# A change to a kernel

A Trainium2 kernel in raw Bass. Each change is traced through the code before it is run; then its result is given, and at the end why.

## The inputs

From the reference program:

~~~python
kernel_name = 'mk_seq_postln_d2_jaxref_r4_6f1f05'
~~~

The reference program's inputs, by name, type and shape:

~~~text
L0_attn_x: float32 [1, 2048, 512]
L0_attn_Wq: float32 [512, 512]
L0_attn_Wk: float32 [512, 512]
L0_attn_Wv: float32 [512, 512]
L0_attn_Wo: float32 [512, 512]
L0_attn_lq1: float32 [16]
L0_attn_lk1: float32 [16]
L0_attn_lq2: float32 [16]
L0_attn_lk2: float32 [16]
L0_ffn_G: float32 [512, 8]
L0_ffn_gate_w: float32 [8, 64, 512]
L0_ffn_up_w: float32 [8, 64, 512]
L0_ffn_down_w: float32 [8, 512, 64]
L0_ffn_lora_A: float32 [8, 16, 512]
L0_ffn_lora_B: float32 [8, 512, 16]
L1_attn_W_in: float32 [8512, 512]
L1_attn_conv_w: float32 [4352, 1, 4]
L1_attn_conv_b: float32 [4352]
L1_attn_dt_bias: float32 [64]
L1_attn_A_log: float32 [64]
L1_attn_D_param: float32 [64]
L1_attn_norm_w: float32 [4096]
L1_attn_W_out: float32 [512, 4096]
L1_ffn_w_gate: int8 [512, 2048]
L1_ffn_w_up: int8 [512, 2048]
L1_ffn_w_down: int8 [2048, 512]
L1_ffn_s_gate: float32 [2048]
L1_ffn_s_up: float32 [2048]
L1_ffn_s_down: float32 [512]
~~~

## The kernel

This version passes the check below. Parts that the changes do not touch are left out, as marked.

~~~python
import math
from contextlib import ExitStack
import concourse.bass as bass
from concourse import mybir
F32 = mybir.dt.float32
F32R = mybir.dt.float32r
BF16 = mybir.dt.bfloat16
ALU = mybir.AluOpType
ACT = mybir.ActivationFunctionType
AX = mybir.AxisListType
ds = bass.ds
P = 128
T = 2048
E = 512
TT = T // P
EK = E // P
CHUNK = 512
NCH = T // CHUNK
LN_EPS = 1e-5
NEG = -3.0e38
HD = 16
PAIRS = 16
VD = 2 * HD
LAMBDA_INIT = 0.8 - 0.6 * math.exp(-0.3 * 12)
def constants(nc, g):
    made = g.sem("constants_made")
    with nc.Block() as block:
        @block.gpsimd
        def _(pool):
            pool.memset(g.ident[:, :], 0.0).then_inc(made, 1)
            pool.memset(g.identb[:, :], 0.0).then_inc(made, 1)
            pool.memset(g.causal[:, :], 0.0).then_inc(made, 1)
            pool.memset(g.causalT[:, :], 0.0).then_inc(made, 1)
            pool.wait_ge(made, 4)
            for m in (g.ident, g.identb):
                pool.affine_select(out=m[:, :], in_=m[:, :], compare_op=ALU.not_equal, fill=1.0, base=0,
                                   pattern=[[-1, P]], channel_multiplier=1).then_inc(made, 1)
            pool.affine_select(out=g.causal[:, :], in_=g.causal[:, :], compare_op=ALU.is_ge, fill=NEG, base=0,
                               pattern=[[-1, P]], channel_multiplier=1).then_inc(made, 1)
            pool.affine_select(out=g.causalT[:, :], in_=g.causalT[:, :], compare_op=ALU.is_ge, fill=NEG, base=0,
                               pattern=[[1, P]], channel_multiplier=-1).then_inc(made, 1)
# ... lines 42 to 47 left out
def qkv(nc, g, xT, Wq, Wk, Wv, QD, KD):
    with ExitStack() as ctx:
        sb = lambda name, shape, dt=F32: ctx.enter_context(nc.sbuf_tensor(name, shape, dt))
# ... lines 51 to 57 left out
        ps = [ctx.enter_context(nc.psum_tensor(f"qkv_ps{i}", [P, CHUNK], F32)) for i in range(8)]
# ... lines 59 to 62 left out
        prod, high, low = g.sem("qk_prod"), g.sem("qk_high"), g.sem("qk_low")
        out = [g.sem(f"qk_out{i}") for i in range(NS)]
        v_prod, v_done = g.sem("v_prod"), g.sem("v_done")
        outs = [(w, m, c) for c in range(NCH) for w in range(2) for m in range(EK)]
        with nc.Block() as block:
            @block.sync
            def _(sp):
                def load_x(c):
                    src = xT[:, c * CHUNK:(c + 1) * CHUNK].rearrange("(k p) n -> p k n", p=P)
                    sp.dma_start(xraw[:, c % 2, :, :], src).then_inc(x_in[c % 2], 16)
                for w, W in enumerate((Wq, Wk, Wv)):
# ... lines 74 to 76 left out
                for c in range(2, NCH):
                    sp.wait_ge(x_low, c - 1)
                    load_x(c)
                for n, (w, m, c) in enumerate(outs):
                    sp.wait_ge(low, n + 1)
                    for part, s in enumerate((sh, sl)):
                        sp.dma_start((QD, KD)[w][part, m * P:(m + 1) * P, c * CHUNK:(c + 1) * CHUNK],
# ... lines 84 to 87 left out
            def _(act):
                def x_part(c):
                    act.wait_ge(x_in[c % 2], 16 * (c // 2 + 1))
                    act.activation(g.xh[:, :, c * CHUNK:(c + 1) * CHUNK], xraw[:, c % 2, :, :], ACT.Copy).then_inc(x_high, 1)
                for w in range(3):
                    act.wait_ge(w_in[w], 16)
                    act.activation(wh[w][:, :, :], wraw[w][:, :, :], ACT.Copy).then_inc(w_high, 1)
                    if w < 2:
                        x_part(w)
                for n, (w, m, c) in enumerate(outs):
# ... lines 98 to 102 left out
                    act.activation(sh[:, n % NS, :], ps[n % 8][:, :], ACT.Copy,
                                   scale=(HD ** -0.5, 1.0)[w]).then_inc(high, 1)
                for i in range(TT):
                    act.wait_ge(v_prod, i + 1)
                    act.activation(g.V[:, i, :], ps[i % 8][:, :], ACT.Copy).then_inc(v_done, 1)
            @block.vector
            def _(dve):
                def x_rest(c):
                    at = slice(c * CHUNK, (c + 1) * CHUNK)
                    dve.wait_ge(x_high, c + 1)
                    dve.tensor_tensor(g.xl[:, :, at], xraw[:, c % 2, :, :], g.xh[:, :, at].bitcast(F32),
# ... lines 114 to 120 left out
                for n, (w, m, c) in enumerate(outs):
                    if n in (4, 8):
                        x_rest(n // 4 + 1)
                    dve.wait_ge(high, n + 1)
                    dve.scalar_tensor_tensor(out=sl[:, n % NS, :], in0=ps[n % 8][:, :], scalar=(HD ** -0.5, 1.0)[w],
                                             in1=sh[:, n % NS, :].bitcast(F32), op0=ALU.mult,
                                             op1=ALU.subtract).then_inc(low, 1)
            @block.tensor
            def _(pe):
                for n, (w, m, c) in enumerate(outs):
                    pe.wait_ge(w_low, w + 1)
                    pe.wait_ge(x_low, c + 1)
                    if n >= 8:
                        pe.wait_ge(low, n - 7)
                    for k in range(EK):
                        mm = product3(pe, ps[n % 8][:, :],
                                      (wh[w][:, k, m * P:(m + 1) * P], wl[w][:, k, m * P:(m + 1) * P]),
                                      (g.xh[:, k, c * CHUNK:(c + 1) * CHUNK], g.xl[:, k, c * CHUNK:(c + 1) * CHUNK]),
                                      start=(k == 0), stop=(k == EK - 1))
                    mm.then_inc(prod, 1)
                pe.wait_ge(w_low, 3)
                for i in range(TT):
                    if i < 8:
                        pe.wait_ge(low, len(outs) - 7 + i)
                    else:
                        pe.wait_ge(v_done, i - 7)
                    for k in range(EK):
                        mm = product3(pe, ps[i % 8][:, :],
                                      (g.xh[:, k, i * P:(i + 1) * P], g.xl[:, k, i * P:(i + 1) * P]),
# ... lines 150 to 179 stand in the diff
        mT = sb("neg_max_turned", [P, P], F32R)
        rL = sb("inv_sums", [P, 4, 2])
        r2 = sb("weight2", [P, 4])
        o1, o2 = sb("out1", [P, 4, VD]), sb("out2", [P, 4, VD])
# ... lines 184 to 208 stand in the diff
                    sp.dma_start(QS[b][64 * s + PARTS + k:64 * s + PARTS + k + 1, :].bitcast(F32),
                                 mT[at:at + TT, :].bitcast(F32)).then_inc(max_in[b], 16)
        with nc.Block() as block:
            @block.gpsimd
# ... lines 213 to 378 stand in the diff
                dve.wait_ge(lam, 2)
                for n in range(2):
                    dve.tensor_reduce(le[:, n:n + 1], lp[:, n, :], AX.X, ALU.add).then_inc(lam_sum, 1)
                dve.wait_ge(lam_exp, 1)
                dve.tensor_tensor(le[:, 0:1], le[:, 3:4], le[:, 2:3], ALU.subtract).then_inc(lam, 1)
                dve.wait_ge(lam, 3)
# ... lines 385 to 408 stand in the diff
        self.items = items
        self.w_in = [g.sem(f"sw_{what}_in{b}") for b in range(2)]
        self.w_high, self.w_low = g.sem(f"sw_{what}_high"), g.sem(f"sw_{what}_low")
    def load_all(self, sp):
        for n, (src, raw, hi, lo) in enumerate(self.items):
            if n >= 2:
                sp.wait_ge(self.w_low, n - 1)
            sp.dma_start(raw, src).then_inc(self.w_in[n % 2], 16)
    def high(self, act, n):
        src, raw, hi, lo = self.items[n]
        act.wait_ge(self.w_in[n % 2], 16 * (n // 2 + 1))
        act.activation(hi, raw, ACT.Copy).then_inc(self.w_high, 1)
    def low(self, dve, n):
        src, raw, hi, lo = self.items[n]
        dve.wait_ge(self.w_high, n + 1)
        dve.tensor_tensor(lo, raw, hi.bitcast(F32), ALU.subtract).then_inc(self.w_low, 1)
def rms_norm(nc, g, A):
    with ExitStack() as ctx:
        sb = lambda name, shape, dt=F32: ctx.enter_context(nc.sbuf_tensor(name, shape, dt))
        sq = sb("rn_sq", [P, 2, E])
        ms = sb("rn_ms", [P, TT, PAIRS])
        squared, summed = g.sem("rn_squared"), g.sem("rn_summed")
        biased, rooted, inverted, scaled = g.sem("rn_biased"), g.sem("rn_rooted"), g.sem("rn_inv"), g.sem("rn_scaled")
        with nc.Block() as block:
            @block.scalar
            def _(act):
                for i in range(TT):
                    if i >= 2:
                        act.wait_ge(summed, i - 1)
                    act.activation(sq[:, i % 2, :], A[:, i, :], ACT.Square).then_inc(squared, 1)
# ... lines 439 to 441 left out
            def _(dve):
                for i in range(TT):
                    dve.wait_ge(squared, i + 1)
                    dve.tensor_reduce(ms[:, i, :], sq[:, i % 2, :].rearrange("p (h d) -> p h d", d=VD), AX.X,
                                      ALU.add).then_inc(summed, 1)
                dve.wait_ge(summed, TT)
                c = 1.0 - LAMBDA_INIT
                dve.tensor_scalar(ms[:, :, :], ms[:, :, :], 1.0 / VD / c / c, LN_EPS / c / c, ALU.mult, ALU.add).then_inc(biased, 1)
                dve.wait_ge(rooted, 1)
                dve.reciprocal(ms[:, :, :], ms[:, :, :]).then_inc(inverted, 1)
                dve.wait_ge(inverted, 1)
                for i in range(TT):
                    a = A[:, i, :].rearrange("p (h d) -> p h d", d=VD)
                    dve.tensor_tensor(a, a, ms[:, i, :].unsqueeze(2).to_broadcast([P, PAIRS, VD]), ALU.mult).then_inc(scaled, 1)
def turn(nc, g, X, xh, xl, mv=None, weights=None):
    tag = g.tag()
    split_after = {} if weights is None else {3 * n + 2: n for n in range(len(weights.items))}
    with ExitStack() as ctx:
        rstd = ctx.enter_context(nc.sbuf_tensor(f"rstd{tag}", [P, TT], F32))
        tp = [ctx.enter_context(nc.psum_tensor(f"turn{tag}_{b}", [P, EK, P], F32)) for b in range(LOADB)]
        eps, root, inv, normed = (g.sem(f"{n}{tag}") for n in ("ln_eps", "ln_root", "ln_inv", "ln_normed"))
        turned, high, low = (g.sem(f"{n}{tag}") for n in ("turned", "turn_high", "turn_low"))
        with nc.Block() as block:
            @block.sync
            def _(sp):
                if weights is not None:
                    weights.load_all(sp)
            @block.scalar
            def _(act):
                if mv is not None:
                    act.wait_ge(eps, 1)
                    act.activation(rstd[:, :], rstd[:, :], ACT.Sqrt).then_inc(root, 1)
                for i in range(TT):
                    act.wait_ge(turned, i + 1)
                    act.activation(xh[:, :, i * P:(i + 1) * P], tp[i % LOADB][:, :, :], ACT.Copy).then_inc(high, 1)
                    if i in split_after:
                        weights.high(act, split_after[i])
            @block.vector
            def _(dve):
                if mv is not None:
                    dve.tensor_scalar(rstd[:, :], mv[:, :, 1], LN_EPS, None, ALU.add).then_inc(eps, 1)
                    dve.wait_ge(root, 1)
                    dve.reciprocal(rstd[:, :], rstd[:, :]).then_inc(inv, 1)
                    dve.wait_ge(inv, 1)
                ahead = 4 if mv is not None else 0
                for i in range(TT + ahead):
                    if mv is not None and i < TT:
                        dve.tensor_scalar(X[:, i, :], X[:, i, :], mv[:, i, 0:1], rstd[:, i:i + 1], ALU.subtract,
                                          ALU.mult).then_inc(normed, 1)
                    if i >= ahead:
                        n = i - ahead
                        dve.wait_ge(high, n + 1)
                        dve.tensor_tensor(xl[:, :, n * P:(n + 1) * P], tp[n % LOADB][:, :, :],
                                          xh[:, :, n * P:(n + 1) * P].bitcast(F32), ALU.subtract).then_inc(low, 1)
                        if n in split_after:
                            weights.low(dve, split_after[n])
            @block.tensor
            def _(pe):
                for i in range(TT):
                    if mv is not None:
                        pe.wait_ge(normed, i + 1)
                    if i >= LOADB:
                        pe.wait_ge(low, i - LOADB + 1)
                    for k in range(EK):
                        mm = pe.transpose(tp[i % LOADB][:, k, :], X[:, i, k * P:(k + 1) * P], g.ident[:, :])
                    mm.then_inc(turned, 1)
def project_out(nc, g, x_dram, X, ah, al, wh, wl, mv):
    NB = 4
    with ExitStack() as ctx:
        xin = ctx.enter_context(nc.sbuf_tensor("po_x", [P, NB, E], F32))
        st = ctx.enter_context(nc.sbuf_tensor("po_stats", [P, 2, 6], F32))
        ps = [ctx.enter_context(nc.psum_tensor(f"po_ps{b}", [P, E], F32)) for b in range(NB)]
        x_in = [g.sem(f"po_x{b}") for b in range(NB)]
        done, added, stats, aggr = g.sem("po_done"), g.sem("po_added"), g.sem("po_stats"), g.sem("po_aggr")
        with nc.Block() as block:
# ... lines 517 to 523 left out
            def _(pe):
                for i in range(TT):
# ... lines 526 to 530 left out
                    mm.then_inc(done, 1)
            @block.vector
            def _(dve):
                for i in range(TT):
                    dve.wait_ge(done, i + 1)
                    dve.wait_ge(x_in[i % NB], 16 * (i // NB + 1))
                    dve.tensor_tensor(X[:, i, :], ps[i % NB][:, :], xin[:, i % NB, :], ALU.add).then_inc(added, 1)
                    dve.wait_ge(added, i + 1)
                    dve.bn_stats(st[:, i % 2, :], X[:, i, :]).then_inc(stats, 1)
                    dve.wait_ge(stats, i + 1)
                    dve.bn_aggr(mv[:, i, :], st[:, i % 2, :]).then_inc(aggr, 1)
EX = 8
# ... lines 543 to 545 left out
def moe(nc, g, X, xh, xl, W, mv):
    AR = EX * RANK + EX
    with ExitStack() as ctx:
        sb = lambda name, shape, dt=F32: ctx.enter_context(nc.sbuf_tensor(name, shape, dt))
# ... lines 550 to 557 left out
        with ExitStack() as inner:
            ps = [inner.enter_context(nc.psum_tensor(f"moe_ar{b}", [P, AR], F32)) for b in range(4)]
            made, prod, read_l, read_r = g.sem("moe_made"), g.sem("moe_prod"), g.sem("moe_read_l"), g.sem("moe_read_r")
            step, exped = g.sem("moe_step"), g.sem("moe_exped")
            with nc.Block() as block:
                @block.gpsimd
                def _(pool):
                    pool.memset(lower[:, :, :], 1.0).then_inc(made, 1)
                    pool.wait_ge(made, 1)
                    pool.affine_select(out=lower[:, :, :], in_=lower[:, :, :], compare_op=ALU.is_gt, fill=0.0, base=0,
                                       pattern=[[1, EX], [-1, EX]], channel_multiplier=0).then_inc(made, 1)
# ... lines 569 to 623 left out
        pb = lambda n, s: ctx.enter_context(nc.psum_tensor(n, s, F32))
# ... lines 625 to 627 left out
        turned, high, low, down = g.sem("moe_turned"), g.sem("moe_high"), g.sem("moe_low"), g.sem("moe_down")
# ... lines 629 to 710 left out
    return tuple(ctx.enter_context(nc.sbuf_tensor(f"{name}_{s}", shape, F32R)) for s in ("high", "low"))
# ... lines 712 to 715 left out
TAPS = 4
CL = P
XO, BO, DTO = DI, 2 * DI, 2 * DI + 2 * NS
GH = 4
GROUPS = NH // GH
# ... lines 721 to 724 left out
HT = HC * CL
KINDS = 4
def scan_inputs(nc, g, xh, xl, W, ch, dt_bias, A_log, D):
    with ExitStack() as ctx:
        sb = lambda name, shape, dt=F32: ctx.enter_context(nc.sbuf_tensor(name, shape, dt))
# ... lines 730 to 739 left out
        with ExitStack() as inner:
            ps = [inner.enter_context(nc.psum_tensor(f"si_ps{b}", [P, CHUNK], F32)) for b in range(8)]
            with nc.Block() as block:
# ... lines 743 to 781 left out
                def _(dve):
# ... lines 783 to 786 left out
                    for tap in range(TAPS):
                        for j in range(2):
                            src = raw[:, j, tap:tap + T]
# ... lines 790 to 798 left out
        step, exped = g.sem("si_step"), g.sem("si_exped")
# ... lines 800 to 829 left out
        upto, after, ones = sb("si_upto", [P, P]), sb("si_after", [P, P]), sb("si_ones", [P, P])
        made, summed, sexp, copied = g.sem("si_made"), g.sem("si_summed"), g.sem("si_sexp"), g.sem("si_copied")
        stored = g.sem("si_stored")
        with ExitStack() as inner:
            ps = [inner.enter_context(nc.psum_tensor(f"si_sum{b}", [P, HC, NH], F32)) for b in range(6)]
            with nc.Block() as block:
                @block.gpsimd
                def _(pool):
# ... lines 838 to 840 left out
                    pool.affine_select(out=upto[:, :], in_=upto[:, :], compare_op=ALU.is_ge, fill=0.0, base=0,
                                       pattern=[[1, P]], channel_multiplier=-1).then_inc(made, 1)
                    pool.affine_select(out=after[:, :], in_=after[:, :], compare_op=ALU.is_gt, fill=0.0, base=0,
                                       pattern=[[-1, P]], channel_multiplier=1).then_inc(made, 1)
# ... lines 845 to 939 left out
def scan_half(nc, g, hf, S, D, Wg, WoT, tables, hist, ssq_dram, acc_dram):
    NBK = HT // CHUNK
    CB4 = CHUNK // CL
    first = hf * GROUPS
    with ExitStack() as ctx:
        sb = lambda name, shape, dt=F32: ctx.enter_context(nc.sbuf_tensor(f"{name}_{hf}", shape, dt))
        pb = lambda name, shape: ctx.enter_context(nc.psum_tensor(f"{name}_{hf}", shape, F32))
# ... lines 947 to 951 left out
        later = sb("sc_later", [P, GH, P], BF16)
# ... lines 953 to 983 left out
        with nc.Block() as block:
            @block.sync
            def _(sp):
                sp.dma_start(wr[:, :, :], Wg[0:1, :, :].rearrange("o (k p) n -> p (o k) n", p=P)).then_inc(S["w_raw"], 16)
                for blk in range(NBK):
                    at = slice(blk * CHUNK, (blk + 1) * CHUNK)
# ... lines 990 to 1002 left out
                def load_sums(grp):
                    for n in range(3):
                        src = D["sums"][n, ds(grp * GH, GH), hf * HT:(hf + 1) * HT]
# ... lines 1006 to 1048 left out
            def _(pool):
                s0 = n_setup * hf
                pool.wait_ge(S["cleared"], 5 * (hf + 1))
                pool.affine_select(out=later[:, :, :], in_=later[:, :, :], compare_op=ALU.is_ge, fill=NEG, base=0,
                                   pattern=[[0, GH], [1, CL]], channel_multiplier=-1).then_inc(S["setup"], 1)
                for n in range(3):
                    pool.affine_select(out=arhs[:, :, :, :], in_=arhs[:, :, :, :], compare_op=ALU.not_equal, fill=-1.0,
                                       base=-3 - GH * n, pattern=[[0, HC], [-1, GH], [0, CL]],
# ... lines 1057 to 1323 left out
        sb = lambda name, shape, dt=F32: ctx.enter_context(nc.sbuf_tensor(name, shape, dt))
# ... lines 1325 to 1372 left out
FT = FF // P
def ffn_weights(nc, g, sources, parts_of):
    (Wgate, Wup, Wdown), (wg, wu, wd) = sources, parts_of
    SLOTS8 = 4
    with ExitStack() as ctx:
        w32 = ctx.enter_context(nc.sbuf_tensor("ff_w8", [P, SLOTS8, FF // 4], mybir.dt.int32))
# ... lines 1379 to 1381 left out
        rows = [(W[k * P:(k + 1) * P, :], w[:, k, :]) for W, w in ((Wgate, wg), (Wup, wu)) for k in range(EK)]
# ... lines 1383 to 1406 left out
        sb = lambda name, shape, dt=F32: ctx.enter_context(nc.sbuf_tensor(name, shape, dt))
        pb = lambda name: ctx.enter_context(nc.psum_tensor(name, [P, CHUNK], F32))
# ... lines 1409 to 1419 left out
        gate, up, silu, fused, high, low = (g.sem("ff_" + n) for n in ("gate", "up", "silu", "fused", "high", "low"))
        down, scaled, added, stats, kept = (g.sem("ff_" + n) for n in ("down", "scaled", "added", "stats", "kept"))
        ITER, PER = 2, 2 * FT
# ... lines 1423 to 1511 left out
def norm_out(nc, g, X, st_all, out):
    with ExitStack() as ctx:
        mv = ctx.enter_context(nc.sbuf_tensor("no_mv", [P, TT, 2], F32))
        rstd = ctx.enter_context(nc.sbuf_tensor("no_rstd", [P, TT], F32))
        eps, root, inv, normed, stored = (g.sem("no_" + n) for n in ("eps", "root", "inv", "normed", "stored"))
# ... lines 1517 to 1540 left out
class Shared:
    def __init__(self, nc, ctx):
        self.nc, self.ctx, self.turns, self.sems = nc, ctx, 0, []
        self.ident = self.sbuf("ident", [P, P])
        self.identb = self.sbuf("identb", [P, P], BF16)
        self.causal = self.sbuf("causal", [P, P], BF16)
        self.causalT = self.sbuf("causalT", [P, P], BF16)
        self.neg_lam = self.sbuf("neg_lam", [P, 1])
    def sbuf(self, name, shape, dt=F32):
        return self.ctx.enter_context(self.nc.sbuf_tensor(name, shape, dt))
    def sem(self, name):
        self.sems.append(self.nc.alloc_semaphore(name=name))
        return self.sems[-1]
# ... lines 1554 to 1573 left out
def two_layers(nc, x, xT, Wq, Wk, Wv, Wo, lq1, lk1, lq2, lk2, first, gate, up, down, lora_b, scan_first, chan_table,
               dt_bias, A_log, Wg, WoT, norm_table, w_gate, w_up, w_down, scales, s_down, out):
    def dram(name, shape, dt=F32):
        return nc.dram_tensor(name, shape, dt, kind="Internal").ap()
    by_row = lambda a: a.rearrange("(k p) n -> p k n", p=P)
    with ExitStack() as ctx:
# ... lines 1580 to 1582 left out
        D = dict(small=dram("scan_small", [P, GROUPS * HALVES * KINDS * HC * GH]), sums=dram("scan_sums", [3, NH, T], BF16),
# ... lines 1584 to 1594 left out
        with nc.sbuf_tensor("V_then_X", [P, TT, E], F32) as X:
            g.V = X
            with nc.sbuf_tensor("xh", [P, EK, T], F32R) as g.xh, nc.sbuf_tensor("xl", [P, EK, T], F32R) as g.xl:
                qkv(nc, g, xT, Wq, Wk, Wv, QD, KD)
            with nc.sbuf_tensor("A", [P, TT, E], F32) as g.A:
                attention(nc, g, QD, KD, (lq1, lk1, lq2, lk2))
                g.end_stage()
                with ExitStack() as c:
                    ah, al = parts(nc, c, "aT", [P, EK, T])
                    raw = c.enter_context(nc.sbuf_tensor("wo_raw", [P, EK * E], F32))
# ... lines 1605 to 1608 left out
            with ExitStack() as c:
                xh, xl = parts(nc, c, "xT", [P, EK, T])
                with ExitStack() as c2:
                    raw = [c2.enter_context(nc.sbuf_tensor(f"moe_raw{b}", [P, EK * E], F32)) for b in range(2)]
# ... lines 1613 to 1620 left out
                with ExitStack() as c2:
                    raw = c2.enter_context(nc.sbuf_tensor("scan_raw", [P, EK * 2 * NS + EK * NH], F32))
# ... lines 1623 to 1639 left out
        S = scan_semaphores(g)
# ... lines 1641 to 1643 left out
        with nc.sbuf_tensor("X_1", [P, TT, E], F32) as X, ExitStack() as ff:
# ... lines 1645 to 1672 left out
        first=c(np.concatenate([i["L0_ffn_lora_A"].reshape(-1, E).T, i["L0_ffn_G"]], 1)),
# ... lines 1674 to 1692 left out
~~~

## The check

Each version is built for the chip and then run in the instruction-level simulator with its race detector on. The run must end, and the outputs must be finite and agree with the reference within bounds. A version can fail by a data race, a semaphore race, a deadlock, NaN or inf, wrong values, a read of memory that it has not written, or a refusal by the build. The simulator fills memory that was never written with NaN and refuses most reads of bytes that still belong to an earlier tile. The race detector takes semaphore waits and drains, with what follows from them, as order. Queue order serves between TensorE's matmuls and transposes, except in the row-tile case below; on another engine it does not order a compute instruction's write after an earlier compute instruction's read, whatever the distance. It also counts as data races, when nothing orders them, two engines on one PSUM bank and 32-partition quadrant, reads included; two matmuls from different row tiles of one tiling mode into one bank and quadrant; and two Pool instructions in which different Q7 cores both read or both write the same 16 partitions, the cores being counted from each operand's start partition. A wait on an engine's compute instruction covers its earlier compute instructions. Most reads of SBUF or PSUM bytes last written under another tensor's name are refused, padding included.

## Change 1, to the kernel above

~~~diff
--- before.py
+++ after.py
@@ -150,30 +150,57 @@
                                       (wh[2][:, k, :], wl[2][:, k, :]), start=(k == 0), stop=(k == EK - 1))
                     mm.then_inc(v_prod, 1)
 def attention(nc, g, QD, KD, lams):
-    ITER = PAIRS // 2
     PARTS = 3 * HD
     FULL = PARTS + 2
-    OUT = 64 + VD + 1
+    MV = 64
+    LEAD, NPT, RING = 2, 4, 3
     units = [(c, j) for c in range(NCH) for j in range(4 * c + 4)]
-    chunks = [(i, s, c) for i in range(TT) for s in range(2) for c in range(i // 4 + 1)]
-    NU, NC = len(units), len(chunks)
+    tiles = [(i, c) for i in range(TT) for c in range(i // 4 + 1)]
+    NU, NM = len(units), len(tiles)
     ends = [units.index((c, 4 * c + 3)) for c in range(NCH)]
-    AHEAD, PER = 8, 3
-    M_AT = NU - 3
+    diag = [u for u, (c, j) in enumerate(units) if j >= 4 * c]
+    ND = len(diag)
+    FIRST, TURN_AT = 3, 35
+    twice = (13, 15, 17, 19, 25, 27, 29, 31, 33)
+    before_v, after_v, at = {}, {}, 0
+    for u in range(FIRST, TURN_AT - 1):
+        before_v[u], at = (at,), at + 1
+        if u in twice:
+            after_v[u], at = (at,), at + 1
+    assert at == NM
+    place = {("max", -1, t, s): 2 * t + s for t in range(NM) for s in range(2)}
+    place["turn", -1] = 2 * NM
+    for p in range(PAIRS):
+        more = p < PAIRS - 1
+        for u in range(NU):
+            for t in before_v.get(u, ()) if more else ():
+                for s in range(2):
+                    place["max", p, t, s] = len(place)
+            if u == TURN_AT and more:
+                place["turn", p] = len(place)
+            if u == 1 and p:
+                place["out", p - 1, NCH - 1] = len(place)
+            if u - 1 in ends:
+                place["out", p, ends.index(u - 1)] = len(place)
+            for t in after_v.get(u, ()) if more else ():
+                for s in range(2):
+                    place["max", p, t, s] = len(place)
+    place["out", PAIRS - 1, NCH - 1] = len(place)
     def width(u):
         c, j = units[u]
         return CHUNK - P * max(j - 4 * c, 0)
-    def chunk_range(u):
-        first = min(max(u - AHEAD, 0) * PER, NC)
-        return range(first, min(first + PER, NC) if u >= AHEAD else first)
-    assert chunk_range(M_AT - 2).stop == NC
+    def tile_width(t):
+        i, c = tiles[t]
+        return min(CHUNK, (i + 1) * P - c * CHUNK)
     with ExitStack() as ctx:
         sb = lambda name, shape, dt=F32: ctx.enter_context(nc.sbuf_tensor(name, shape, dt))
         QS = [sb(f"QS{b}", [P, T], F32R) for b in range(2)]
         KS = [sb(f"KS{b}", [P, T], F32R) for b in range(2)]
-        VS = [sb(f"VS{b}", [P, TT, 2, OUT]) for b in range(2)]
-        PT = [sb(f"probs{b}", [P, 2, CHUNK]) for b in range(3)]
+        VS = [sb(f"VS{b}", [P, TT, MV]) for b in range(2)]
+        PT = [sb(f"probs{b}", [P, 2, CHUNK]) for b in range(NPT)]
         OT = [sb(f"outT{b}", [P, CHUNK]) for b in range(2)]
+        later = sb("later_keys", [P, CHUNK])
+        masked_out = sb("masked_scores", [P, 2, CHUNK])
         part = sb("part_max", [P, TT, 2, NCH])
         nm = sb("neg_max", [P, 2, TT])
         mp = sb("neg_max_parts", [P, P], F32R)
@@ -184,25 +211,23 @@
         lv = sb("lambda_vecs", [P, 4, HD])
         lp = sb("lambda_products", [P, 2, HD])
         le = sb("lambda_sums", [P, 4])
-        pa = [ctx.enter_context(nc.psum_tensor(f"max_scores{i}", [P, CHUNK], F32)) for i in range(2)]
+        ring = [ctx.enter_context(nc.psum_tensor(f"ring{i}", [P, CHUNK], F32)) for i in range(RING)]
         pb = [ctx.enter_context(nc.psum_tensor(f"prob_scores{i}", [P, 2, CHUNK], F32)) for i in range(2)]
         po = ctx.enter_context(nc.psum_tensor("times_v", [P, CHUNK], F32))
-        tp = ctx.enter_context(nc.psum_tensor("turned_out", [P, 4, P], F32))
         setup, lam_in, lam, lam_sum, lam_exp = (g.sem("at_" + n) for n in ("setup", "lam_in", "lam", "lam_sum", "lam_exp"))
         loaded, max_in = [[g.sem(f"{n}{b}") for b in range(2)] for n in ("at_loaded", "at_max_in")]
-        max_scored, max_part, max_all = g.sem("max_scored"), g.sem("max_part"), g.sem("max_all")
-        max_high, max_low, max_turned, max_copied = (g.sem("max_" + n) for n in ("high", "low", "turned", "copied"))
-        scored, exped, v_staged, pv = g.sem("scored"), g.sem("exped"), g.sem("v_staged"), g.sem("pv")
-        out_copied, out_turned, out_inv, out_weight = (g.sem("out_" + n) for n in ("copied", "turned", "inv", "weight"))
-        out_weighed, out_read, out_done = g.sem("out_weighed"), g.sem("out_read"), g.sem("out_done")
+        filled, emptied = g.sem("ring_filled"), g.sem("ring_emptied")
+        max_all, max_high, max_low = (g.sem("max_" + n) for n in ("all", "high", "low"))
+        scored, exped, hidden, v_staged = g.sem("scored"), g.sem("exped"), g.sem("later_hidden"), g.sem("v_staged")
+        pt_free, po_free = g.sem("probs_free"), g.sem("times_v_free")
+        out_inv, out_weight, out_weighed, out_done = (g.sem("out_" + n) for n in ("inv", "weight", "weighed", "done"))
         def load(sp, b, pair):
             for s in range(2):
                 for r in range(3):
                     at = 64 * s + HD * r
                     for dst, src, which in ((QS, QD, r // 2), (KS, KD, r % 2)):
-                        sp.dma_start(dst[b][at:at + HD, :].bitcast(F32), src[which, ds(pair * VD + s * HD, HD), :]).then_inc(loaded[b], 16)
-        def max_rows(sp, b, n):
-            sp.wait_ge(max_copied, n)
+                        sp.dma_start(dst[b][at:at + HD, :].bitcast(F32), src[which, pair * VD + s * HD:pair * VD + (s + 1) * HD, :]).then_inc(loaded[b], 16)
+        def max_rows(sp, b):
             for k in range(2):
                 for s in range(2):
                     at = (2 * k + s) * TT
@@ -213,166 +238,186 @@
             def _(pool):
                 for b in range(2):
                     pool.memset(KS[b][:, :].bitcast(F32), 1.0).then_inc(setup, 1)
-                for b in range(2):
-                    pool.memset(VS[b][:, :, :, :], 0.0).then_inc(setup, 1)
                 pool.memset(mp[:, :].bitcast(F32), 0.0).then_inc(setup, 1)
                 pool.memset(part[:, :, :, :], NEG).then_inc(setup, 1)
-                pool.wait_ge(setup, 6)
+                pool.memset(later[:, :], 0.0).then_inc(setup, 1)
                 for b in range(2):
-                    for s in range(2):
-                        pool.memset(VS[b][:, :, s, 64 * s + VD], 1.0).then_inc(setup, 1)
+                    pool.memset(VS[b][:, :, :], 0.0).then_inc(setup, 1)
+                pool.wait_ge(setup, 7)
+                pool.affine_select(out=later[:, CHUNK - P:], in_=later[:, CHUNK - P:], compare_op=ALU.is_ge, fill=NEG, base=0,
+                                   pattern=[[-1, P]], channel_multiplier=1).then_inc(setup, 1)
+                for b in range(2):
+                    pool.memset(VS[b][:, :, VD], 1.0).then_inc(setup, 1)
+                for b in range(NPT):
+                    pool.memset(PT[b][:, :, :], 0.0).then_inc(pt_free, 1)
+                pool.memset(OT[0][:, :], 0.0).then_inc(po_free, 1)
+                for p in range(PAIRS):
+                    pool.tensor_copy(VS[p % 2][:, :, 0:VD], g.V[:, :, p * VD:(p + 1) * VD]).then_inc(v_staged, 1)
+                    for u in diag:
+                        pool.wait_ge(exped, p * NU + u + 1)
+                        keys = PT[u % NPT][:, :, 0:P]
+                        pool.affine_select(out=keys, in_=keys, compare_op=ALU.is_ge, fill=0.0, base=0,
+                                           pattern=[[0, 2], [1, P]], channel_multiplier=-1).then_inc(hidden, 1)
             @block.sync
             def _(sp):
                 for n, v in enumerate(lams):
                     sp.dma_start(lv[:, n, :], v.partition_broadcast(P)).then_inc(lam_in, 16)
                 sp.wait_ge(setup, 2)
-                load(sp, 0, 0)
-                max_rows(sp, 0, 1)
-                def stage(it, b, last):
-                    sp.wait_ge(scored, it * 2 * NU + b * NU)
-                    load(sp, 1 - b, 2 * it + b if last and b else 2 * it + b + 1)
-                    max_rows(sp, 1 - b, 2 * it + b + 2)
-                with sp.Fori(0, ITER - 1) as it:
-                    for b in range(2):
-                        stage(it, b, False)
-                for b in range(2):
-                    stage(ITER - 1, b, True)
-                sp.wait_ge(loaded[0], (ITER + 1) * 16 * 12)
-                sp.wait_ge(max_in[0], (ITER + 1) * 64)
+                for p in range(PAIRS):
+                    if p >= 2:
+                        sp.wait_ge(scored, (p - 1) * NU + 1)
+                    load(sp, p % 2, p)
+                    sp.wait_ge(emptied, place["turn", p - 1] + 1)
+                    max_rows(sp, p % 2)
+                sp.wait_ge(max_in[1], PAIRS // 2 * 64)
             @block.tensor
             def _(pe):
-                def max_scores(b, base, n):
-                    i, s, c = chunks[n]
-                    w = min(CHUNK, (i + 1) * P - c * CHUNK)
-                    pe.wait_ge(max_part, base + max(n - 1, 0))
-                    rows = slice(64 * s, 64 * s + PARTS)
-                    mm = pe.matmul(pa[n % 2][:, 0:w], QS[b][rows, i * P:(i + 1) * P], KS[b][rows, c * CHUNK:c * CHUNK + w],
-                                   start=True, stop=True)
-                    if c == i // 4:
-                        mm = pe.matmul(pa[n % 2][:, w - P:w], g.identb[:, :], g.causal[:, :], start=False, stop=True,
-                                       skip_group_check=True)
-                    mm.then_inc(max_scored, 1)
-                def turn_maxima(n):
-                    pe.wait_ge(max_low, n)
-                    pe.transpose(tp[:, 0, :], mp[:, :].bitcast(F32), g.ident[:, :]).then_inc(max_turned, 1)
-                def scores(p, b, u):
+                def slot(n):
+                    return ring[n % RING]
+                def await_ring(n):
+                    if n >= RING:
+                        pe.wait_ge(emptied, n - RING + 1)
+                def max_scores(p, t):
+                    i, c = tiles[t]
+                    w = tile_width(t)
+                    b = (p + 1) % 2
+                    await_ring(place["max", p, t, 1])
+                    for s in range(2):
+                        rows = slice(64 * s, 64 * s + PARTS)
+                        pe.matmul(slot(place["max", p, t, s])[:, 0:w], QS[b][rows, i * P:(i + 1) * P], KS[b][rows, c * CHUNK:c * CHUNK + w],
+                                  start=True, stop=True).then_inc(filled, 1)
+                def scores(b, u):
                     c, j = units[u]
                     w = width(u)
-                    pe.wait_ge(exped, p * NU + max(u - 1, 0))
                     for s in range(2):
                         rows = slice(64 * s, 64 * s + FULL)
                         mm = pe.matmul(pb[u % 2][:, s, 0:w], KS[b][rows, j * P:(j + 1) * P],
                                        QS[b][rows, (c + 1) * CHUNK - w:(c + 1) * CHUNK], start=True, stop=True)
-                        if j >= 4 * c:
-                            mm = pe.matmul(pb[u % 2][:, s, 0:P], g.identb[:, :], g.causalT[:, :], start=False, stop=True,
-                                           skip_group_check=True)
                     mm.then_inc(scored, 1)
-                def times_v(p, b, u, chunk=None):
+                def times_v(p, u):
                     c, j = units[u]
                     w = width(u)
-                    pe.wait_ge(exped, p * NU + u + 1)
+                    if u in diag:
+                        pe.wait_ge(hidden, p * ND + diag.index(u) + 1)
+                    else:
+                        pe.wait_ge(exped, p * NU + u + 1)
                     if u == 0:
-                        pe.wait_ge(v_staged, (p + 1) * 2)
+                        pe.wait_ge(v_staged, p + 1)
                     if j == 0:
-                        pe.wait_ge(out_copied, p * NCH + c)
-                    for s in range(2):
-                        mm = pe.matmul(po[0:OUT, CHUNK - w:CHUNK], VS[b][:, j, s, :], PT[u % 3][:, s, 0:w],
-                                       start=(j == 0 and s == 0), stop=(j == 4 * c + 3 and s == 1))
-                        if s == 0 and chunk is not None:
-                            max_scores(1 - b, (p + 1) * NC, chunk)
-                    mm.then_inc(pv, 1)
+                        pe.wait_ge(po_free, p * NCH + c + 1)
+                    halves = 2 if w > 256 else 1
+                    h = w // halves
+                    for n in range(halves):
+                        for s in range(2):
+                            mm = pe.matmul(po[MV * s:MV * (s + 1), CHUNK - w + n * h:CHUNK - w + (n + 1) * h], VS[p % 2][:, j, :],
+                                           PT[u % NPT][:, s, n * h:(n + 1) * h], start=(j == 0 and n == 0), stop=(j == 4 * c + 3))
+                    mm.then_inc(pt_free, 1)
                 def turn_out(p, c):
-                    pe.wait_ge(out_copied, p * NCH + c + 1)
-                    pe.wait_ge(out_read, p * NCH + c)
-                    if c == 0 or c == NCH - 1:
-                        pe.wait_ge(max_copied, p + 1 + (c == NCH - 1))
+                    n = place["out", p, c]
+                    await_ring(n)
+                    pe.wait_ge(po_free, p * NCH + c + 2)
                     for k in range(4):
-                        mm = pe.transpose(tp[:, k, 0:OUT], OT[c % 2][0:OUT, k * P:(k + 1) * P], g.ident[0:OUT, 0:OUT])
-                    mm.then_inc(out_turned, 1)
+                        mm = pe.transpose(slot(n)[:, k * P:(k + 1) * P], OT[c % 2][:, k * P:(k + 1) * P], g.ident[:, :])
+                    mm.then_inc(filled, 1)
+                def turn_maxima(p):
+                    n = place["turn", p]
+                    await_ring(n)
+                    pe.wait_ge(max_low, p + 2)
+                    pe.transpose(slot(n)[:, 0:P], mp[:, :].bitcast(F32), g.ident[:, :]).then_inc(filled, 1)
                 pe.wait_ge(setup, 10)
                 pe.wait_ge(loaded[0], 16 * 12)
-                for n in range(NC):
-                    max_scores(0, 0, n)
-                turn_maxima(1)
-                with pe.Fori(0, ITER) as it:
-                    for b in range(2):
-                        p = it * 2 + b
-                        pe.wait_ge(max_in[b], (it + 1) * 64)
-                        for u in range(NU):
-                            scores(p, b, u)
-                            if u == AHEAD:
-                                pe.wait_ge(loaded[1 - b], (it + 1 + b) * 16 * 12)
-                            mine = list(chunk_range(u)) + [None] * PER
-                            if mine[0] is not None:
-                                max_scores(1 - b, (p + 1) * NC, mine[0])
-                            if u >= 1:
-                                times_v(p, b, u - 1, mine[1])
-                            if mine[2] is not None:
-                                max_scores(1 - b, (p + 1) * NC, mine[2])
-                            if u - 3 in ends:
-                                turn_out(p, ends.index(u - 3))
-                            if u == M_AT:
-                                pe.wait_ge(out_read, p * NCH + NCH - 1)
-                                turn_maxima(p + 2)
-                        times_v(p, b, NU - 1)
-                        turn_out(p, NCH - 1)
+                for t in range(NM):
+                    max_scores(-1, t)
+                turn_maxima(-1)
+                pe.wait_ge(max_in[0], 64)
+                for u in range(LEAD):
+                    scores(0, u)
+                for p in range(PAIRS):
+                    more = p < PAIRS - 1
+                    for u in range(NU):
+                        n = p * NU + u
+                        if u == FIRST and more:
+                            pe.wait_ge(loaded[(p + 1) % 2], ((p + 1) // 2 + 1) * 16 * 12)
+                        if u + LEAD == NU and more:
+                            pe.wait_ge(max_in[(p + 1) % 2], ((p + 1) // 2 + 1) * 64)
+                        if u + LEAD < NU or more:
+                            pe.wait_ge(exped, n + 1)
+                            scores((p + (u + LEAD) // NU) % 2, (u + LEAD) % NU)
+                        for t in before_v.get(u, ()) if more else ():
+                            max_scores(p, t)
+                        if u == TURN_AT and more:
+                            turn_maxima(p)
+                        if u == 1 and p:
+                            turn_out(p - 1, NCH - 1)
+                        if u - 1 in ends:
+                            turn_out(p, ends.index(u - 1))
+                        times_v(p, u)
+                        for t in after_v.get(u, ()) if more else ():
+                            max_scores(p, t)
+                turn_out(PAIRS - 1, NCH - 1)
             @block.scalar
             def _(act):
+                def exp(u):
+                    w = width(u)
+                    act.activation(PT[u % NPT][:, :, 0:w], pb[u % 2][:, :, 0:w], ACT.Exp).then_inc(exped, 1)
                 act.wait_ge(lam_sum, 2)
                 act.activation(le[:, 2:4], le[:, 0:2], ACT.Exp).then_inc(lam_exp, 1)
-                with act.Fori(0, ITER) as it:
-                    for b in range(2):
-                        p = it * 2 + b
-                        def copy_out(c):
-                            act.wait_ge(pv, p * NU + ends[c] + 1)
-                            act.wait_ge(out_turned, p * NCH + c - 1 if c or b else it * 2 * NCH)
-                            act.activation(OT[c % 2][0:OUT, :], po[0:OUT, :], ACT.Copy).then_inc(out_copied, 1)
-                        for u in range(NU):
-                            w = width(u)
-                            act.wait_ge(scored, p * NU + u + 1)
-                            act.wait_ge(pv, p * NU + max(u - 2, 0))
-                            act.activation(PT[u % 3][:, :, 0:w], pb[u % 2][:, :, 0:w], ACT.Exp).then_inc(exped, 1)
-                            if u - 1 in ends:
-                                copy_out(ends.index(u - 1))
-                        copy_out(NCH - 1)
+                for n in range(PAIRS * NU + LEAD):
+                    if n < PAIRS * NU:
+                        act.wait_ge(scored, n + 1)
+                        act.wait_ge(pt_free, n + 1)
+                        exp(n % NU)
+                    if n >= LEAD and (n - LEAD) % NU in ends:
+                        c = ends.index((n - LEAD) % NU)
+                        act.wait_ge(pt_free, n - LEAD + 1 + NPT)
+                        act.activation(OT[c % 2][:, :], po[:, :], ACT.Copy).then_inc(po_free, 1)
             @block.vector
             def _(dve):
-                def maxima(base, ns):
-                    for n in ns:
-                        i, s, c = chunks[n]
-                        w = min(CHUNK, (i + 1) * P - c * CHUNK)
-                        dve.wait_ge(max_scored, base + n + 1)
-                        dve.tensor_reduce(part[:, i, s, c:c + 1], pa[n % 2][:, 0:w], AX.X, ALU.max).then_inc(max_part, 1)
-                def split_maxima(n):
-                    dve.wait_ge(max_part, n * NC)
+                def slot(n):
+                    return ring[n % RING]
+                def maxima(p, t):
+                    i, c = tiles[t]
+                    w = tile_width(t)
+                    for s in range(2):
+                        n = place["max", p, t, s]
+                        to = part[:, i, s, c:c + 1]
+                        dve.wait_ge(filled, n + 1)
+                        if c == i // 4:
+                            if n >= 2:
+                                dve.wait_ge(emptied, n - 1)
+                            dve.tensor_tensor_reduce(out=masked_out[:, s, 0:w], in0=slot(n)[:, 0:w], in1=later[:, CHUNK - w:], scale=1.0,
+                                                     scalar=NEG, op0=ALU.add, op1=ALU.max, accum_out=to).then_inc(emptied, 1)
+                        else:
+                            dve.tensor_reduce(to, slot(n)[:, 0:w], AX.X, ALU.max).then_inc(emptied, 1)
+                def split_maxima(p):
+                    n = place["turn", p]
+                    dve.wait_ge(emptied, n)
                     dve.tensor_reduce(nm[:, :, :].rearrange("p s i -> p i s"), part[:, :, :, :], AX.X, ALU.max,
                                       negate=True).then_inc(max_all, 1)
-                    dve.wait_ge(max_all, n)
+                    dve.wait_ge(max_all, p + 2)
                     flat = nm[:, :, :].rearrange("p s i -> p (s i)")
-                    dve.wait_ge(max_turned, n - 1)
                     dve.tensor_copy(mp[:, 0:2 * TT], flat).then_inc(max_high, 1)
-                    dve.wait_ge(max_high, n)
+                    dve.wait_ge(max_high, p + 2)
                     dve.tensor_tensor(mp[:, 2 * TT:4 * TT], flat, mp[:, 0:2 * TT].bitcast(F32), ALU.subtract).then_inc(max_low, 1)
-                def copy_maxima(n):
-                    dve.wait_ge(max_turned, n)
-                    if not isinstance(n, int):
-                        dve.wait_ge(*stored_before)
-                    dve.tensor_copy(mT[:, :], tp[:, 0, :]).then_inc(max_copied, 1)
+                    if p >= 0:
+                        dve.wait_ge(max_in[p % 2], (p // 2 + 1) * 64)
+                    dve.wait_ge(filled, n + 1)
+                    dve.tensor_copy(mT[:, :], slot(n)[:, 0:P]).then_inc(emptied, 1)
                 def combine(p, c):
-                    n = p * NCH + c
-                    dve.wait_ge(out_turned, n + 1)
-                    sums = tp[:, :, :].rearrange("p k (s n) -> p k s n", s=2)[:, :, :, VD]
-                    dve.reciprocal(rL[:, :, :], sums).then_inc(out_inv, 1)
-                    dve.wait_ge(out_inv, n + 1)
+                    n, m = place["out", p, c], p * NCH + c
+                    dve.wait_ge(filled, n + 1)
+                    tp = slot(n)[:, :].rearrange("p (k s n) -> p k s n", k=4, s=2)
+                    dve.reciprocal(rL[:, :, :], tp[:, :, :, VD]).then_inc(out_inv, 1)
+                    dve.wait_ge(out_inv, m + 1)
                     dve.tensor_scalar(r2[:, :], rL[:, :, 1], g.neg_lam[:, :], None, ALU.mult).then_inc(out_weight, 1)
-                    dve.tensor_tensor(o1[:, :, :], tp[:, :, 0:VD], rL[:, :, 0].unsqueeze(2).to_broadcast([P, 4, VD]),
+                    dve.tensor_tensor(o1[:, :, :], tp[:, :, 0, 0:VD], rL[:, :, 0].unsqueeze(2).to_broadcast([P, 4, VD]),
                                       ALU.mult).then_inc(out_weighed, 1)
-                    dve.wait_ge(out_weight, n + 1)
-                    dve.tensor_tensor(o2[:, :, :], tp[:, :, 64:64 + VD], r2[:, :].unsqueeze(2).to_broadcast([P, 4, VD]),
-                                      ALU.mult).then_inc(out_read, 1)
-                    dve.wait_ge(out_weighed, n + 1)
-                    dve.wait_ge(out_read, n + 1)
-                    dve.tensor_tensor(g.A[:, 4 * c:4 * c + 4, ds(p * VD, VD)], o1[:, :, :], o2[:, :, :], ALU.add).then_inc(out_done, 1)
+                    dve.wait_ge(out_weight, m + 1)
+                    dve.tensor_tensor(o2[:, :, :], tp[:, :, 1, 0:VD], r2[:, :].unsqueeze(2).to_broadcast([P, 4, VD]),
+                                      ALU.mult).then_inc(emptied, 1)
+                    dve.wait_ge(out_weighed, m + 1)
+                    dve.wait_ge(emptied, n + 1)
+                    dve.tensor_tensor(g.A[:, 4 * c:4 * c + 4, p * VD:(p + 1) * VD], o1[:, :, :], o2[:, :, :], ALU.add).then_inc(out_done, 1)
                 dve.wait_ge(lam_in, 64)
                 for n in range(2):
                     dve.tensor_tensor(lp[:, n, :], lv[:, 2 * n, :], lv[:, 2 * n + 1, :], ALU.mult).then_inc(lam, 1)
@@ -385,24 +430,23 @@
                 dve.tensor_scalar(g.neg_lam[:, :], le[:, 0:1], -LAMBDA_INIT, None, ALU.add).then_inc(lam, 1)
                 dve.wait_ge(lam, 4)
                 dve.wait_ge(setup, 10)
-                maxima(0, range(NC))
-                split_maxima(1)
-                copy_maxima(1)
-                with dve.Fori(0, ITER) as it:
-                    for b in range(2):
-                        p = it * 2 + b
-                        for s in range(2):
-                            dve.tensor_copy(VS[b][:, :, s, 64 * s:64 * s + VD], g.V[:, :, ds(p * VD, VD)]).then_inc(v_staged, 1)
-                        for u in range(NU):
-                            maxima((p + 1) * NC, chunk_range(u))
-                            if u - 4 in ends:
-                                combine(p, ends.index(u - 4))
-                            if u == M_AT - 1:
-                                split_maxima(p + 2)
-                            if u == M_AT:
-                                stored_before = (max_in[b], (it + 1) * 64)
-                                copy_maxima(p + 2)
-                        combine(p, NCH - 1)
+                for t in range(NM):
+                    maxima(-1, t)
+                split_maxima(-1)
+                for p in range(PAIRS):
+                    more = p < PAIRS - 1
+                    for u in range(NU):
+                        for t in before_v.get(u, ()) if more else ():
+                            maxima(p, t)
+                        if u == TURN_AT and more:
+                            split_maxima(p)
+                        if u == 1 and p:
+                            combine(p - 1, NCH - 1)
+                        if u - 1 in ends:
+                            combine(p, ends.index(u - 1))
+                        for t in after_v.get(u, ()) if more else ():
+                            maxima(p, t)
+                combine(PAIRS - 1, NCH - 1)
 LOADB = 4
 class Weights:
     def __init__(self, g, what, items):
~~~

### Trace

1. Hunks in order.
 - Tables: `units` stays, `chunks` becomes `tiles`; `place` numbers every PSUM ring use; `LEAD, NPT, RING = 2, 4, 3`. VS shrinks to `[P, TT, 64]`, PT grows to four buffers, `later` and `masked_out` are new.
 - PSUM and semaphores: `ring` takes 3 banks, `pb` 2×2, `po` 1; `filled`/`emptied` replace the max/out semaphores; `pt_free`, `po_free` and `hidden` are new.
 - Pool: builds `later`, clears PT and OT[0], stages V, masks probabilities.
 - Sync, PE, ACT: fully unrolled pairs; the loads wait on `scored` and `emptied`.
 - DVE: masked maxima by `tensor_tensor_reduce`; split, combine and copies follow the ring.

2. Tables. NU = 4+8+12+16 = 40, `ends` = 3, 11, 23, 39. NM = 4·(1+2+3+4) = 40. The loop `range(3, 34)` gives 31 trips plus 9 of `twice`, so `assert at == NM` holds. `place["turn", -1]` = 80 follows entries 0..79. Inside a pair, `place` lists before_v, turn, the u==1 output, the u-1 output, after_v. PE and DVE both issue in that order, so ring numbers match on both sides.

3. Space. The ring, pb and po total 3+4+1 = 8 banks, exactly all. In SBUF, VS drops from 24832 to 8192 bytes, PT gains 4096, `later` 2048, `masked_out` 4096, so the total falls.

4. Ring reuse. `await_ring(place["max", p, t, 1])` waits emptied ≥ n−2, where n is the s=1 index; entries up to n−3 are read out. The s=0 entry n−1 needs n−4, included. For n=3 it waits 1, for n=80 (turn) it waits 78. Each entry increments `emptied` once: the reduce, the mT copy, or the o2 product, which is the last read of its slot. Row tiles at partitions 0 and 64 go to consecutive slots, thus different banks; a bank is reused only after its DVE read. pb gives each s its own bank. No bank conflict here.

5. pb and PT. At u, PE waits exped ≥ n+1 and then writes scores(u+2) into pb[u%2], whose exp(u) is done; NU is even, so parity survives pairs. ACT's exp n waits `pt_free` ≥ n+1: four memsets plus times_v(n−4) is 4+n−3 = n+1. Correct for n=0 (memset of PT[0]), n=4 (times_v(0)), n=639.

6. Is `pt_free` a semaphore race, having Pool and PE increments? PE's first comes after `hidden` ≥ 1 (u=0 is diagonal), a Pool instruction queued after all four memsets, and a wait covers earlier ones. So values 1..4 come from Pool alone. `po_free` likewise: ACT's first copy follows times_v(3), long after PE's wait for 1 and after the OT[0] memset. Both orders are forced.

7. po. `halves` is 2 for w=512 (h=256) and w=384 (h=192). At j=0, n=0 each s starts over its own 64 partitions, two quadrants; the Trainium skill's PSUM page says such a start clears the bits of the whole bank on only the quadrants written. So n=1 without start finds clear bits and overwrites, and s=1 does not disturb s=0. j=0 is always 512 wide, including c=0, so all 128 partitions × 512 columns are written before ACT's full copy. The column tiles may share a bank; K=128 means no row tile split.

8. Output path. ACT at n=end+2 runs exp(end+2), then waits pt_free ≥ end+1+4, that is times_v(end), and copies. PE issued scores(end+2) at u=end before times_v(end), so ACT cannot starve. turn_out at u=end+1 waits po_free p·4+c+2, including that copy, and the next j=0 waits (c+1)+1, the same. For end=39 the trailing scores are units 0 and 1 of the next pair, issued at u=38 and 39; the final pair has `n < PAIRS * NU` guarding the exp. No cycle. OT[c%2] rewrite: copy c waits times_v of its own end, queued after turn_out(c−2), so that read is covered.

9. Pool. Setup counts: 2+1+1+1+2 = 7, then 1+2 = 10, matching PE and DVE waits. The VS staging copy for p follows the wait exped p·40, whose exp waited times_v(p·40−5), so all readers of pair p−2 are finished. VS zeroing is ordered by setup 7, and the ones column is disjoint from 0:VD. Every operand starts at partition 0 and lies in SBUF, so cores keep their own partitions.

10. Masks. `later` keeps zero where query ≥ key in the last 128 columns; `later[:, CHUNK - w:]` aligns its end with the tile's diagonal block. In keys, `pattern=[[0, 2], [1, P]], channel_multiplier=-1` keeps query ≥ key, the first P columns of a diagonal unit being its own block. Could exp of an unmasked future score overflow? It is compared with the row's masked maximum; scale HD^-0.5 with 16 dimensions makes a gap above 88 implausible, though the input scale lies in the unprinted part. The fill then replaces the value.

11. DVE maxima. `tensor_tensor_reduce` has one PSUM input and one SBUF input, legal. masked_out[s] is rewritten at n at earliest after n−2, and `wait_ge(emptied, n - 1)` covers it. The init NEG with max and scale 1.0 gives the masked maximum; NEG plus a score stays finite.

12. Split. It waits emptied n, all part writes. nm is rewritten after the previous turn's `filled`, which PE gave after `max_low`; this also covers mp's transpose read. mT waits max_in[p%2] ≥ (p//2+1)·64, the DMAs of pair p, the previous contents. The pair p+1 rows then go out after `emptied` turn+1.

13. Combine. Does the next combine overwrite o1 while the last add reads it? It waits out_inv m+1, and that reciprocal sits behind the add in the DVE queue, so the wait covers the add. rL and r2 readers were awaited through out_weighed and emptied. The view `k=4, s=2` puts sums at columns 32 and 96, where VS has its ones column.

14. Loads. For p≥2 SP waits scored (p−1)·40+1, behind every scores of p−2; maxima of p−2 ran earlier still. QS rows 48 and 49 are in the same safety. PE waits loaded at FIRST and max_in at u=38 for pair p+1; turn is at 35, so DVE and SP can answer. The last `max_in[1]` count is 8·64 = 512, matching pair 15.

15. Forecast: no fault is found. The riskiest new access is the second half of times_v, written without start beside an open group; `start=(j == 0 and n == 0)` with the per-bank clear closes it. Residual doubt lies in the check's view of that group and of `tensor_tensor_reduce`. The version should pass.

Verdict before the run: it passes the check (chance of passing: 82 in 100).

### Result

The version passed the check. It also gave the right result on a Trainium2 chip.

## Why change 1 passed

A near version failed with a data race:

~~~text
RaceCondition: Single-core race (core 0)
WRITE(masked_scores) without proper synchronization with prior op WRITE(masked_scores) which is DVE instruction #48, but this WRITE is only synchronized with DVE instructions through #47.
[cut]
~~~

From that version to this one:

~~~diff
--- before.py
+++ after.py
@@ -384,4 +384,6 @@
                         dve.wait_ge(filled, n + 1)
                         if c == i // 4:
+                            if n >= 2:
+                                dve.wait_ge(emptied, n - 1)
                             dve.tensor_tensor_reduce(out=masked_out[:, s, 0:w], in0=slot(n)[:, 0:w], in1=later[:, CHUNK - w:], scale=1.0,
                                                      scalar=NEG, op0=ALU.add, op1=ALU.max, accum_out=to).then_inc(emptied, 1)
~~~

The weakest place is the scratch output `masked_out[:, s, 0:w]`, which no instruction reads. Its two halves are rewritten by every diagonal tile, and DVE queue order does not order those writes; under the check's stated rule only waits and drains do.

In the first tiles (i below 4, c = 0) every tile is diagonal, so half s written at ring number n was last written at n−2. `dve.wait_ge(emptied, n - 1)` covers entries 0 to n−2, exactly that write. For n = 0 and 1 there is no earlier write, hence `if n >= 2`.

Without the line, only `filled` orders the writes, through PE. For tile 1, `await_ring(place["max", p, t, 1])` takes n = 3 and waits `emptied` ≥ 1, which covers entry 0 only. The s=0 write at n = 2 is then ordered after n = 0, but the s=1 write at n = 3 is not ordered after n = 1. The near version's message says the same: synchronized through #47 while the prior write is #48. Likely #47 is entry 0 and #48 entry 1; the message does not name the tiles.

The deciding rule comes from the check text and the message. For s=1 the ring wait is one entry short because with `RING` = 3 it covers entries up to n−3, while the half is rewritten every two entries; the s=0 half is covered only because the one wait is made for the s=1 number.

The trace in hindsight. Step 11 decided it: it found the rewrite of `masked_out` two ring entries later and the line `wait_ge(emptied, n - 1)` that closes it, which is the very line the near version lacked. No step's conclusion is found false, but step 8's `turn_out` at u=end+1 holds only for the first three chunks: the last chunk's stands at `u == 1` of the next pair, or after the loop for the last pair, and the next j=0 still waits the same count. Step 15 ranked the second half of times_v as the riskiest access instead; that also held. Step 10 rested on a guess about the input scale, which the unprinted setup decides; the pass shows that no overflow reached the outputs on the check's inputs. The check's acceptance of the open group in `po` and of `tensor_tensor_reduce`, left in doubt, is settled by the pass, and the right result on the chip covers the chip run made.

To carry over. When a DVE instruction gains a scratch output that nothing reads, check that each rewrite of it waits for the previous write to the same bytes, and count whether the ring wait already implied through the other engine reaches that entry or stops one short.
